# A change to a kernel

A Trainium2 kernel in Tile for eight cores. Each change is traced through the code before it is run; then its result is given, and at the end why.

## The inputs

From the reference program:

~~~python
kernel_name = 'mk_seq_postln_d1_jaxref_r4_55e439'
~~~

The reference program's inputs, by name, type and shape, before any split over the cores:

~~~text
L0_attn_x: bfloat16 [2, 2048, 256]
L0_attn_Wq: bfloat16 [1024, 256]
L0_attn_Wk: bfloat16 [1024, 256]
L0_attn_Wv: bfloat16 [256, 256]
L0_attn_Wdl: bfloat16 [192, 256]
L0_attn_Wdt: bfloat16 [16, 256]
L0_attn_Wout: bfloat16 [256, 256]
L0_attn_A_log: bfloat16 [16]
L0_attn_dt_bias: bfloat16 [16]
L0_attn_Lp: bfloat16 [16, 12]
L0_attn_ln_g: bfloat16 [256]
L0_attn_ln_b: bfloat16 [256]
L0_ffn_wf: bfloat16 [256, 256]
L0_ffn_uf: bfloat16 [256, 256]
L0_ffn_bf: bfloat16 [256]
L0_ffn_wi: bfloat16 [256, 256]
L0_ffn_ui: bfloat16 [256, 256]
L0_ffn_bi: bfloat16 [256]
L0_ffn_wc: bfloat16 [256, 256]
L0_ffn_uc: bfloat16 [256, 256]
L0_ffn_bc: bfloat16 [256]
L0_ffn_wo: bfloat16 [256, 256]
L0_ffn_uo: bfloat16 [256, 256]
L0_ffn_bo: bfloat16 [256]
L0_ffn_in_c: bfloat16 [256]
~~~

## The kernel

This version passes the check below.

~~~python
import ml_dtypes
import numpy as np
import concourse.bass as bass
from concourse import mybir
from concourse.kernels.custom_comms.mesh import tile_mesh_allgather_device
from concourse.libnrt import PhysicalAddress, get_dma_mask_from_physical
from concourse.libnrt_rust import logical_to_physical_core_id
BF = mybir.dt.bfloat16
F32 = mybir.dt.float32
AF = mybir.ActivationFunctionType
ALU = mybir.AluOpType
GROUPS = [list(range(8))]
NODES = [32, 16, 8, 4, 2, 1]
KOFF = [0, 32, 48, 56, 60, 62]
def input_shard_spec():
    return {"L0_attn_x": (None, ("core_a", "core_b", "hbm"), None)}
def core_address(logical, arm):
    return PhysicalAddress.from_phys(logical_to_physical_core_id(logical, arm.node_id_4), node_id=arm.node_id_4)
def _const_table():
    tau = np.arange(128)
    ident = np.eye(128, dtype=np.float32)
    mr = np.zeros((128, 64), np.float32)
    ml = np.zeros((128, 64), np.float32)
    for l in range(1, 7):
        for t in range(128):
            k = KOFF[l - 1] + ((t % 64) >> l)
            if t & (1 << (l - 1)):
                mr[t, k] = 1.0
            else:
                ml[t, k] = 1.0
    id64 = (np.arange(64)[None, :] == (tau % 64)[:, None]).astype(np.float32)
    deltas = []
    for l in range(1, 8):
        half = 1 << (l - 1)
        d = np.zeros((128, 128), np.float32)
        for t in range(128):
            m = ((t >> l) << l) + half
            if t & half:
                d[m : t + 1, t] = 1.0
            else:
                d[t + 1 : m, t] = 1.0
        deltas.append(d)
    deltas.append((tau[:, None] <= tau[None, :]).astype(np.float32))
    deltas.append((tau[:, None] > tau[None, :]).astype(np.float32))
    deltas.append(np.ones((128, 128), np.float32))
    return np.concatenate([ident, mr, ml, id64] + deltas, axis=1).astype(ml_dtypes.bfloat16)
SOURCES = [[0, 2, 4, 6], [0, 1, 4, 5], [0, 1, 2, 3]]
def _rank_table():
    tab = np.zeros((8, 20), np.float32)
    for p in range(8):
        tab[p, 0:8] = np.arange(8) < p
        for l, srcs in enumerate(SOURCES):
            for j, r in enumerate(srcs):
                tab[p, 8 + 4 * l + j] = 0.0 if r < p and (r >> l) == (p >> l) ^ 1 else -30000.0
    return tab
def kernel(tc, ins, outs):
    nc = tc.nc
    out = outs[0]
    I = {k[3:]: v for k, v in ins.items()}
    pid = nc.sync.partition_id()
    ctab = nc.inline_tensor(_const_table(), name="ctab")
    rtab = nc.inline_tensor(_rank_table(), name="rtab")
    NCT = 128 + 64 * 3 + 1280
    with (
        tc.sbuf_pool(name="sb", bufs=1) as sb,
        tc.sbuf_pool(name="wk", bufs=2) as wk,
        tc.psum_pool(name="pa", bufs=4) as pap,
        tc.psum_pool(name="pb", bufs=4) as pbp,
    ):
        def pm():
            return pap.tile([128, 512], F32, name="ma", tag="a")
        def pf():
            return pbp.tile([128, 512], F32, name="mb", tag="b")
        def pta():
            return pap.tile([128, 1024], BF, name="ta", tag="a")
        def ptb():
            return pbp.tile([128, 1024], BF, name="tb", tag="b")
        x_nat = sb.tile([128, 4, 256], BF, name="x_nat")
        ct = sb.tile([128, NCT], BF, name="ct")
        xT = sb.tile([128, 2, 512], BF, name="xT")
        wdT = sb.tile([128, 2, 208], BF, name="wdT")
        wvT = sb.tile([128, 2, 256], BF, name="wvT")
        wkT = sb.tile([128, 2, 1024], BF, name="wkT")
        wqT = sb.tile([128, 2, 1024], BF, name="wqT")
        woT = sb.tile([128, 2, 256], BF, name="woT")
        fT = sb.tile([128, 8, 2, 256], BF, name="fT")
        wdt_n = sb.tile([16, 256], BF, name="wdt_n")
        wdl_n = sb.tile([96, 2, 256], BF, name="wdl_n")
        bc_small = sb.tile([128, 16 + 16 + 192], BF, name="bc_small")
        gb = sb.tile([128, 2, 256], BF, name="gb")
        rm = sb.tile([128, 20], F32, name="rm")
        suf = sb.tile([128, 8, 16], F32, name="suf")
        nc.vector.memzero(suf[:, 7, :])
        vec = sb.tile([8, 128], BF, name="vec")
        bo = sb.tile([128, 256], BF, name="bo")
        nc.gpsimd.memzero(bo[:])
        nc.scalar.dma_start(out=x_nat[:], in_=I["attn_x"][:, :, :].rearrange("b (c p) d -> p (b c) d", p=128))
        nc.scalar.dma_start(out=wdt_n[:], in_=I["attn_Wdt"][:, :])
        nc.scalar.dma_start(out=wdl_n[:], in_=I["attn_Wdl"][:, :].rearrange("(o p) d -> p o d", p=96))
        nc.sync.dma_start(out=ct[:, 0:128], in_=ctab[:, 0:128])
        nc.sync.dma_start_transpose(out=wkT[:], in_=I["attn_Wk"][:, :])
        nc.sync.dma_start_transpose(out=wvT[:], in_=I["attn_Wv"][:, :])
        nc.sync.dma_start_transpose(out=wqT[:], in_=I["attn_Wq"][:, :])
        nc.sync.dma_start(out=ct[:, 128:], in_=ctab[:, 128:])
        nc.sync.dma_start(out=rm[:], in_=rtab[bass.ds(pid, 1), :].squeeze(0).partition_broadcast(128))
        nc.scalar.dma_start(out=bc_small[:, 0:16], in_=I["attn_A_log"][:].partition_broadcast(128))
        nc.scalar.dma_start(out=bc_small[:, 16:32], in_=I["attn_dt_bias"][:].partition_broadcast(128))
        nc.scalar.dma_start(out=bc_small[:, 32:224], in_=I["attn_Lp"][:, :].flatten().partition_broadcast(128))
        for i, nm in enumerate(["ffn_bf", "ffn_bi", "ffn_bc", "ffn_in_c"]):
            nc.gpsimd.dma_start(out=vec[2 * i : 2 * i + 2, :], in_=I[nm][:].rearrange("(k p) -> k p", p=128))
        nc.gpsimd.dma_start(out=bo[0:1, :], in_=I["ffn_bo"][:].unsqueeze(0))
        nc.gpsimd.dma_start(out=gb[:, 0, :], in_=I["attn_ln_g"][:].partition_broadcast(128))
        nc.gpsimd.dma_start(out=gb[:, 1, :], in_=I["attn_ln_b"][:].partition_broadcast(128))
        ident = ct[:, 0:128]
        mr = ct[:, 128:192]
        ml = ct[:, 192:256]
        id64 = ct[:, 256:320]
        def delta(i):
            return ct[:, 320 + 128 * i : 448 + 128 * i]
        ones1 = sb.tile([128, 128], BF, name="ones1")
        nc.gpsimd.memset(ones1[:], 1.0)
        warm = sb.tile([128, 512], BF, name="warm")
        nc.vector.memzero(warm[:])
        pw = pm()
        for i in range(7):
            nc.tensor.matmul(pw[:], lhsT=warm[:, 0:128], rhs=warm[:], start=True, stop=True)
        mrx = sb.tile([128, 64, 16], BF, name="mrx")
        mlx = sb.tile([128, 64, 16], BF, name="mlx")
        nc.gpsimd.tensor_copy(out=mlx[:], in_=ml.unsqueeze(2).broadcast_to([128, 64, 16]))
        nc.gpsimd.tensor_copy(out=mrx[:], in_=mr.unsqueeze(2).broadcast_to([128, 64, 16]))
        s7 = sb.tile([128, 4, 8, 2, 16], BF, name="s7")
        s8 = sb.tile([128, 2, 8, 2, 16], BF, name="s8")
        sl = sb.tile([128, 2, 3, 8, 2, 16], BF, name="sl")
        nc.vector.memzero(s7[:])
        nc.vector.memzero(s8[:])
        nc.vector.memzero(sl[:])
        mhalf = sb.tile([128, 4], F32, name="mhalf")
        nc.vector.memset(mhalf[:], -0.5)
        xr = sb.tile([128, 2, 2, 64, 16], BF, name="xr")
        xl = sb.tile([128, 2, 2, 64, 16], BF, name="xl")
        nc.vector.memzero(xr[:, :, :, 63, :])
        nc.vector.memzero(xl[:, :, :, 63, :])
        w = sb.tile([128, 4, 2, 512], BF, name="w")
        y0 = sb.tile([128, 4, 256], BF, name="y0")
        y7 = sb.tile([128, 4, 256], BF, name="y7")
        y8 = sb.tile([128, 2, 256], BF, name="y8")
        y9 = sb.tile([128, 4, 3, 256], BF, name="y9")
        nc.vector.memzero(y7[0:64])
        def ord5(ap):
            return ap.rearrange("p t (c two b q) -> p t b two c q", b=2, two=2, c=2)
        def hv(ap):
            return ap.rearrange("p (q two d) -> p two q d", two=2, d=16)
        zdt = sb.tile([128, 1, 64], F32, name="zdt")
        zl = sb.tile([128, 12, 64], F32, name="zl")
        dtp = sb.tile([128, 64], F32, name="dtp")
        sp = sb.tile([128, 12, 64], BF, name="sp")
        g = sb.tile([128, 64], F32, name="g")
        gs = sb.tile([128, 2, 64], BF, name="gs")
        e = sb.tile([128, 10, 64], BF, name="e")
        a = sb.tile([128, 8, 64], BF, name="a")
        send = sb.tile([128, 288], BF, name="send")
        xrT = sb.tile([128, 4, 8, 128], BF, name="xrT")
        xlT = sb.tile([128, 4, 8, 128], BF, name="xlT")
        ev, av = ord5(e[:]), ord5(a[:])
        def build(eng, dst, src, mk, c):
            for l in range(6):
                n, k0 = NODES[l], KOFF[l]
                eng.tensor_mul(
                    out=dst[:, c, :, k0 : k0 + n, :],
                    in0=src[:, l, c * 32 : c * 32 + 32].rearrange("p (two u) -> p two u", two=2).unsqueeze(2).broadcast_to([128, 2, n, 16]),
                    in1=mk[:, k0 : k0 + n, :].unsqueeze(1).broadcast_to([128, 2, n, 16]))
        def masks(c, b, src, dst, eng):
            t = ptb()
            for pr in range(8):
                nc.tensor.transpose(t[:, pr * 128 : pr * 128 + 128], src[:, c, :, :, b * 8 + pr].rearrange("p two k -> p (two k)"), ident)
            o = dst[:, 2 * b + c].rearrange("p a b -> p (a b)")
            if eng is nc.scalar:
                return nc.scalar.copy(out=o, in_=t[:])
            return eng.tensor_copy(out=o, in_=t[:])
        with tc.manual_schedule(engines={mybir.EngineType.PE, mybir.EngineType.Pool}):
            dg = sb.tile([128, 64, 64], BF, name="dg")
            qT = sb.tile([128, 8, 512], BF, name="qT")
            kT = sb.tile([128, 8, 512], BF, name="kT")
            kn = sb.tile([128, 4, 1024], BF, name="kn")
            v = sb.tile([128, 4, 256], BF, name="v")
            v9 = sb.tile([128, 4, 256], BF, name="v9")
            v8 = sb.tile([128, 2, 256], BF, name="v8")
            v7 = sb.tile([64, 4, 256], BF, name="v7")
            every = sb.tile([128, 8, 288], BF, name="every")
            av9 = sb.tile([128, 3, 4, 16], BF, name="av9")
            xb = sb.tile([128, 4, 256], F32, name="xb")
            def diag(c):
                nc.gpsimd.tensor_mul(
                    out=dg[:, c * 32 : c * 32 + 32, :],
                    in0=id64.unsqueeze(1).broadcast_to([128, 32, 64]),
                    in1=sp[:, 0, c * 32 : c * 32 + 32].unsqueeze(2).broadcast_to([128, 32, 64]))
            def vscale(eng, dst, bc, typ, ps=slice(0, 128)):
                n = ps.stop - ps.start
                eng.tensor_mul(out=hv(dst), in0=hv(v[ps, bc, :]), in1=ev[ps, typ, bc // 2, :, bc % 2].unsqueeze(3).broadcast_to([n, 2, 8, 16]))
            def ktp(pr):
                p = pm()
                for dk in range(2):
                    nc.tensor.matmul(p[:], lhsT=wkT[:, dk, pr * 128 : pr * 128 + 128], rhs=xT[:, dk, :], start=dk == 0, stop=dk == 1)
                if pr in (2, 3, 4, 5):
                    nc.vector.tensor_copy(out=kT[:, pr, :], in_=p[:])
                else:
                    nc.scalar.copy(out=kT[:, pr, :], in_=p[:])
            def qtp(pr):
                p = pm()
                for dk in range(2):
                    nc.tensor.matmul(p[:], lhsT=wqT[:, dk, pr * 128 : pr * 128 + 128], rhs=xT[:, dk, :], start=dk == 0, stop=dk == 1)
                nc.scalar.activation(out=qT[:, pr, :], in_=p[:], func=AF.Copy, scale=0.125)
            t = ptb()
            for dk in range(2):
                for bc in range(4):
                    nc.tensor.transpose(t[:, dk * 512 + bc * 128 : dk * 512 + bc * 128 + 128], x_nat[:, bc, dk * 128 : dk * 128 + 128], ident)
            nc.vector.tensor_copy(out=xT[:].rearrange("p a b -> p (a b)"), in_=t[:])
            t = ptb()
            for dk in range(2):
                nc.tensor.transpose(t[:, dk * 208 : dk * 208 + 16], wdt_n[:, dk * 128 : dk * 128 + 128], ident[0:16, 0:16])
                for o in range(2):
                    nc.tensor.transpose(t[:, dk * 208 + 16 + o * 96 : dk * 208 + 112 + o * 96], wdl_n[:, o, dk * 128 : dk * 128 + 128], ident[0:96, 0:96])
            nc.vector.tensor_copy(out=wdT[:].rearrange("p a b -> p (a b)"), in_=t[:, 0:416])
            aexp = sb.tile([128, 16], F32, name="aexp")
            nc.scalar.activation(out=aexp[:], in_=bc_small[:, 0:16], func=AF.Exp)
            junk = sb.tile([128, 2], F32, name="junk")
            nc.scalar.activation(out=junk[:, 0:1], in_=aexp[:, 0:1], func=AF.Softplus)
            aneg = sb.tile([128, 2, 2, 2, 8], F32, name="aneg")
            for b in range(2):
                nc.vector.tensor_scalar_mul(out=aneg[:, :, :, b, :], in0=aexp[:].rearrange("p (q two) -> p two q", two=2).unsqueeze(1).broadcast_to([128, 2, 2, 8]), scalar1=-1.0)
            zv = ord5(zl[:])
            zd = ord5(zdt[:])
            ps4 = []
            for bc in range(4):
                b, c = bc // 2, bc % 2
                p = pf()
                ps4.append(p)
                for dk in range(2):
                    nc.tensor.matmul(p[:, 0:208], lhsT=xT[:, dk, bc * 128 : bc * 128 + 128], rhs=wdT[:, dk, :], start=dk == 0, stop=dk == 1)
                nc.vector.tensor_add(out=zd[:, 0, b, :, c, :], in0=p[:, 0:16].rearrange("p (q two) -> p two q", two=2), in1=bc_small[:, 16:32].rearrange("p (q two) -> p two q", two=2))
            nc.scalar.activation(out=dtp[:], in_=zdt[:, 0, :], func=AF.Softplus)
            for bc in range(4):
                b, c = bc // 2, bc % 2
                nc.vector.tensor_mul(
                    out=zv[:, 0:12, b, :, c, :].rearrange("p l two q -> p two q l"),
                    in0=ps4[bc][:, 16:208].rearrange("p (q two l) -> p two q l", two=2, l=12),
                    in1=bc_small[:, 32:224].rearrange("p (q two l) -> p two q l", two=2, l=12))
            nc.vector.tensor_mul(out=g[:], in0=dtp[:], in1=aneg[:].rearrange("p c t b q -> p (c t b q)"))
            nc.vector.tensor_copy(out=gs[:, 0], in_=g[:])
            nc.vector.tensor_sub(out=gs[:, 1], in0=g[:], in1=gs[:, 0])
            nc.scalar.activation(out=sp[:].rearrange("p a b -> p (a b)"), in_=zl[:].rearrange("p a b -> p (a b)"), func=AF.Softplus)
            nc.scalar.activation(out=junk[:, 1:2], in_=sp[:, 11, 63:64], func=AF.Exp)
            diag(0)
            for pr in range(7):
                ktp(pr)
            pe0 = pf()
            pe1 = pf()
            for l in range(7):
                o = pe0[:, l * 64 : l * 64 + 64]
                for hl in range(2):
                    nc.tensor.matmul(o, lhsT=delta(l), rhs=gs[:, hl], start=hl == 0, stop=hl == 1)
            for c, dm in ((1, 7), (0, 8)):
                o = pe0[:, 448:512].rearrange("p (c r) -> p c r", c=2)[:, c]
                for hl in range(2):
                    nc.tensor.matmul(o, lhsT=delta(dm), rhs=gs[:, hl].rearrange("p (c r) -> p c r", c=2)[:, c], start=hl == 0, stop=hl == 1)
            for ti, dm, c_in, c_out in ((0, 7, 0, 1), (1, 8, 1, 0)):
                o = pe1[:, ti * 64 : ti * 64 + 64]
                for hl in range(2):
                    nc.tensor.matmul(o, lhsT=delta(dm), rhs=gs[:, hl], start=hl == 0, stop=False)
                o2 = o.rearrange("p (c r) -> p c r", c=2)[:, c_out]
                for hl in range(2):
                    nc.tensor.matmul(o2, lhsT=delta(9), rhs=gs[:, hl].rearrange("p (c r) -> p c r", c=2)[:, c_in], start=False, stop=hl == 1)
            o = pe1[:, 128:160]
            for c in range(2):
                for hl in range(2):
                    nc.tensor.matmul(o, lhsT=delta(9), rhs=gs[:, hl].rearrange("p (c r) -> p c r", c=2)[:, c], start=c == 0 and hl == 0, stop=c == 1 and hl == 1)
            nc.scalar.activation(out=e[:, 0:8, :].rearrange("p a b -> p (a b)"), in_=pe0[:], func=AF.Exp)
            nc.scalar.activation(out=e[:, 8:10, :].rearrange("p a b -> p (a b)"), in_=pe1[:, 0:128], func=AF.Exp)
            ktp(7)
            nc.vector.tensor_mul(out=a[:], in0=sp[:, 1:9, :], in1=e[:, 0:8, :])
            build(nc.vector, xl, e, mlx, 0)
            build(nc.vector, xr, a, mrx, 0)
            for bc in range(4):
                p = pm()
                for dk in range(2):
                    nc.tensor.matmul(p[:, 0:256], lhsT=xT[:, dk, bc * 128 : bc * 128 + 128], rhs=wvT[:, dk, :], start=dk == 0, stop=dk == 1)
                nc.scalar.copy(out=v[:, bc, :], in_=p[:, 0:256])
            for b in range(2):
                vscale(nc.gpsimd, v8[:, b, :], 2 * b, 7)
            for bc in range(4):
                vscale(nc.gpsimd, v7[:, bc, :], bc, 6, slice(0, 64))
            for bc in range(4):
                t = pta()
                for pr in range(8):
                    nc.tensor.transpose(t[:, pr * 128 : pr * 128 + 128], kT[:, pr, bc * 128 : bc * 128 + 128], ident)
                if bc % 2:
                    nc.vector.tensor_copy(out=kn[:, bc, :], in_=t[:])
                else:
                    nc.scalar.copy(out=kn[:, bc, :], in_=t[:])
            for bc in range(4):
                vscale(nc.vector, v9[:, bc, :], bc, 9)
            for h2 in range(2):
                ps = slice(64 * h2, 64 * h2 + 64)
                nc.vector.tensor_copy(out=send[ps, 256:272], in_=pe1[ps, 128 + 16 * h2 : 144 + 16 * h2])
                nc.vector.tensor_sub(out=send[ps, 272:288], in0=pe1[ps, 128 + 16 * h2 : 144 + 16 * h2], in1=send[ps, 256:272])
            for pr in range(4):
                qtp(pr)
            for b in range(2):
                masks(0, b, xl, xlT, nc.vector)
            p9 = pf()
            for b in range(2):
                for pr in range(8):
                    for c in range(2):
                        bc = 2 * b + c
                        nc.tensor.matmul(p9[:, b * 256 + pr * 32 : b * 256 + pr * 32 + 32], lhsT=kn[:, bc, pr * 128 : pr * 128 + 128], rhs=v9[:, bc, pr * 32 : pr * 32 + 32], start=c == 0, stop=c == 1)
            for h2 in range(2):
                ps = slice(64 * h2, 64 * h2 + 64)
                nc.vector.tensor_copy(out=send[ps, 0:256].rearrange("p (d q) -> p q d", d=16), in_=p9[ps, :].rearrange("p (q two d) -> p two q d", two=2, d=16)[:, h2])
            tile_mesh_allgather_device(tc, every[:], send[:], "R p f -> S p R f", replica_groups=GROUPS)
            nc.sync.dma_start_transpose(out=woT[:], in_=I["attn_Wout"][:, :])
            for i, nm in enumerate(["wf", "wi", "wc", "wo", "uf", "ui", "uc", "uo"]):
                nc.sync.dma_start_transpose(out=fT[:, i, :, :], in_=I["ffn_" + nm][:, :])
            build(nc.gpsimd, xl, e, mlx, 1)
            diag(1)
            nc.gpsimd.tensor_add(out=xb[:], in0=x_nat[:], in1=gb[:, 1, :].unsqueeze(1).broadcast_to([128, 4, 256]))
            for b in range(2):
                masks(0, b, xr, xrT, nc.vector if b else nc.scalar)
            for pr in range(4, 8):
                qtp(pr)
            build(nc.vector, xr, a, mrx, 1)
            yas = [sb.tile([128, 2, 7, 256], BF, name="ya%d" % c) for c in range(2)]
            for c in range(2):
                nc.gpsimd.memzero(yas[c][:])
            def tiles(bc, pool=False):
                b, c = bc // 2, bc % 2
                sco = [pm(), pm()]
                for pr in range(8):
                    for blk in range(2):
                        op = slice(64 * blk, 64 * blk + 64)
                        tk = slice(bc * 128 + blk * 64, bc * 128 + blk * 64 + 64)
                        for par in range(2):
                            rp = slice(64 * par, 64 * par + 64)
                            nc.tensor.matmul(sco[par][op, pr * 64 : pr * 64 + 64], lhsT=kT[rp, pr, tk], rhs=qT[rp, pr, tk], start=True, stop=True)
                msk = [pm(), pm()]
                for pr in range(8):
                    for blk in range(2):
                        op = slice(64 * blk, 64 * blk + 64)
                        tb = slice(blk * 64, blk * 64 + 64)
                        for par in range(2):
                            rp = slice(64 * par, 64 * par + 64)
                            nc.tensor.matmul(msk[par][op, pr * 64 : pr * 64 + 64], lhsT=xlT[rp, bc, pr, tb], rhs=xrT[rp, bc, pr, tb], start=pr == 0, stop=False, skip_group_check=True)
                sc = []
                for par in range(2):
                    d0 = c * 32 + par * 16 + b * 8
                    nc.tensor.matmul(msk[par][:], lhsT=ident, rhs=dg[:, d0 : d0 + 8, :], start=False, stop=True, skip_group_check=True)
                    sc.append(wk.tile([128, 512], BF, name="sc"))
                    nc.scalar.copy(out=sc[par][:], in_=sco[par][:])
                yield
                nc.vector.tensor_mul(out=w[:, bc, 0, :], in0=msk[0][:], in1=sc[0][:])
                yield
                if pool:
                    mk = wk.tile([128, 512], BF, name="mk")
                    nc.scalar.copy(out=mk[:], in_=msk[1][:])
                    yield
                    nc.gpsimd.tensor_mul(out=w[:, bc, 1, :], in0=mk[:], in1=sc[1][:])
                else:
                    nc.vector.tensor_mul(out=w[:, bc, 1, :], in0=msk[1][:], in1=sc[1][:])
            def values(bc):
                pv = [pm(), pm()]
                for h in range(16):
                    for blk in range(2):
                        op = slice(64 * blk, 64 * blk + 64)
                        nc.tensor.matmul(pv[blk][op, h * 16 : h * 16 + 16], lhsT=w[op, bc, h % 2, (h // 2) * 64 : (h // 2) * 64 + 64], rhs=v[op, bc, h * 16 : h * 16 + 16], start=True, stop=True)
                for blk in range(2):
                    op = slice(64 * blk, 64 * blk + 64)
                    nc.scalar.copy(out=y0[op, bc, :], in_=pv[blk][op, 0:256])
            def level78(bc):
                q7 = pf()
                for pr in range(8):
                    nc.tensor.matmul(q7[64:128, pr * 32 : pr * 32 + 32], lhsT=qT[:, pr, bc * 128 + 64 : bc * 128 + 128], rhs=s7[:, bc, pr].rearrange("p a b -> p (a b)"), start=True, stop=True)
                nc.vector.tensor_mul(
                    out=hv(y7[64:128, bc, :]),
                    in0=hv(q7[64:128, 0:256]),
                    in1=av[64:128, 6, bc // 2, :, bc % 2].unsqueeze(3).broadcast_to([64, 2, 8, 16]))
                if bc % 2 == 1:
                    yield
                    b = bc // 2
                    q8 = pf()
                    for pr in range(8):
                        nc.tensor.matmul(q8[:, pr * 32 : pr * 32 + 32], lhsT=qT[:, pr, bc * 128 : bc * 128 + 128], rhs=s8[:, b, pr].rearrange("p a b -> p (a b)"), start=True, stop=True)
                    nc.vector.tensor_mul(
                        out=hv(y8[:, b, :]),
                        in0=hv(q8[:, 0:256]),
                        in1=av[:, 7, b, :, 1].unsqueeze(3).broadcast_to([128, 2, 8, 16]))
            x2 = sb.tile([128, 4, 256], BF, name="x2")
            x2T = sb.tile([128, 2, 512], BF, name="x2T")
            def stats(src, r):
                st = wk.tile([128, 6], F32, name="st")
                nc.vector.bn_stats(out=st[:], in_=src)
                yield
                mv = wk.tile([128, 2], F32, name="mv")
                nc.vector.bn_aggr(out=mv[:], in_=st[:])
                yield
                rs = wk.tile([128, 1], F32, name="rs")
                nc.vector.tensor_scalar_add(out=rs[:], in0=mv[:, 1:2], scalar1=1e-5)
                nc.gpsimd.tensor_tensor(out=rs[:], in0=rs[:], in1=mhalf[:, 0:1], op=ALU.pow)
                r[:] = [mv, rs]
            def finish(bc):
                b = bc // 2
                for hh in range(2):
                    p = pf()
                    pl = p[:, 0:384].rearrange("p (l q x) -> p l q x", l=3, q=4)
                    for pr in range(4):
                        nc.tensor.matmul(pl[:, :, pr, :], lhsT=qT[:, hh * 4 + pr, bc * 128 : bc * 128 + 128], rhs=sl[:, b, :, hh * 4 + pr].rearrange("p l a b -> p l (a b)"), start=True, stop=True)
                    nc.vector.tensor_mul(
                        out=y9[:, bc, :, hh * 128 : hh * 128 + 128].rearrange("p l (g d) -> p l g d", d=16),
                        in0=p[:, 0:384].rearrange("p (l g d) -> p l g d", l=3, d=16),
                        in1=av9[:, :, bc, hh * 8 : hh * 8 + 8].unsqueeze(3).broadcast_to([128, 3, 8, 16]))
                    yield
                srcs = [y0[:, bc], y7[:, bc]] + ([y8[:, b]] if bc % 2 else []) + [y9[:, bc, l] for l in range(3)]
                p = pf()
                for hf in range(2):
                    for i, s in enumerate(srcs):
                        nc.tensor.matmul(p[:, hf * 128 : hf * 128 + 128], lhsT=s[:, hf * 128 : hf * 128 + 128], rhs=ident, start=i == 0, stop=i == len(srcs) - 1)
                yT = wk.tile([128, 256], BF, name="yT")
                nc.scalar.copy(out=yT[:], in_=p[:, 0:256])
                yield
                po = pf()
                for hf in range(2):
                    nc.tensor.matmul(po[:, 0:256], lhsT=yT[:, hf * 128 : hf * 128 + 128], rhs=woT[:, hf, :], start=hf == 0, stop=False)
                nc.tensor.matmul(po[:, 0:256], lhsT=ident, rhs=x_nat[:, bc, :], start=False, stop=True)
                o = wk.tile([128, 256], F32, name="o")
                yield
                r = []
                yield from stats(po[:, 0:256], r)
                yield
                mv, rs = r
                nc.vector.scalar_tensor_tensor(out=o[:], in0=po[:, 0:256], scalar=mv[:, 0:1], in1=gb[:, 0, :], op0=ALU.subtract, op1=ALU.mult)
                yield
                nc.vector.scalar_tensor_tensor(out=o[:], in0=o[:], scalar=rs[:], in1=xb[:, bc, :], op0=ALU.mult, op1=ALU.add)
                yield
                yield from stats(o[:], r)
                yield
                mv, rs = r
                if bc % 2:
                    nc.vector.tensor_scalar(out=x2[:, bc, :], in0=o[:], scalar1=mv[:, 0:1], scalar2=rs[:], op0=ALU.subtract, op1=ALU.mult)
                else:
                    nm = wk.tile([128, 1], F32, name="nm")
                    nc.vector.scalar_tensor_tensor(out=nm[:], in0=mv[:, 0:1], scalar=-1.0, in1=rs[:], op0=ALU.mult, op1=ALU.mult)
                    nc.scalar.activation(out=x2[:, bc, :], in_=o[:], func=AF.Identity, scale=rs[:], bias=nm[:])
                yield
                t = ptb()
                for dk in range(2):
                    nc.tensor.transpose(t[:, dk * 128 : dk * 128 + 128], x2[:, bc, dk * 128 : dk * 128 + 128], ident)
                yield
                nc.scalar.activation(out=x2T[:, :, bc * 128 : bc * 128 + 128], in_=t[:, 0:256].rearrange("p (a b) -> p a b", a=2), func=AF.Copy)
            c1 = sb.tile([128, 2, 2, 128], BF, name="c1")
            c2 = sb.tile([128, 2, 2, 128], BF, name="c2")
            yo = sb.tile([128, 2, 2, 256], BF, name="yo")
            def ffn_step(c, step):
                tk = (2 * step + c) * 128
                pg = [pm(), pm()]
                bias = b6 if step else b60
                nc.tensor.matmul(pg[0][:], lhsT=ident, rhs=bias[:, 0:4].unsqueeze(2).broadcast_to([128, 4, 128]), start=True, stop=False, skip_group_check=True)
                nc.tensor.matmul(pg[1][:, 0:256], lhsT=ident, rhs=bias[:, 4:6].unsqueeze(2).broadcast_to([128, 2, 128]), start=True, stop=False, skip_group_check=True)
                def part(w0, rhs, last):
                    for q in range(3):
                        for mo in range(2):
                            c0 = (q % 2) * 256 + mo * 128
                            for k in range(2):
                                nc.tensor.matmul(pg[q // 2][:, c0 : c0 + 128], lhsT=fT[:, w0 + q, k, mo * 128 : mo * 128 + 128], rhs=rhs[:, k], start=False, stop=last and k == 1, skip_group_check=True)
                yield
                if step:
                    part(4, c1[:, c], False)
                    yield
                part(0, x2T[:, :, tk : tk + 128], True)
                yield
                fi = wk.tile([128, 2, 256], BF, name="fi")
                gg = wk.tile([128, 256], BF, name="gg")
                nc.scalar.activation(out=fi[:].rearrange("p a b -> p (a b)"), in_=pg[0][:], func=AF.Sigmoid)
                nc.scalar.activation(out=gg[:], in_=pg[1][:, 0:256], func=AF.Tanh)
                yield
                ig = wk.tile([128, 256], BF, name="ig")
                fc = wk.tile([128, 256], BF, name="fc")
                prev = c1[:, c] if step else c0b[:]
                nc.vector.tensor_mul(out=fc[:], in0=fi[:, 0, :], in1=prev.rearrange("p a b -> p (a b)"))
                yield
                nc.vector.tensor_mul(out=ig[:], in0=fi[:, 1, :], in1=gg[:])
                yield
                nc.vector.tensor_add(out=(c2 if step else c1)[:, c].rearrange("p a b -> p (a b)"), in0=ig[:], in1=fc[:])
            def ffn_out(c):
                os = [pf()[:, 0:256] for b in range(2)]
                for b in range(2):
                    bc = 2 * b + c
                    nc.tensor.matmul(os[b], lhsT=ones1[:], rhs=bo[:], start=True, stop=False)
                    for dk in range(2):
                        nc.tensor.matmul(os[b], lhsT=x2T[:, dk, bc * 128 : bc * 128 + 128], rhs=fT[:, 3, dk, :], start=False, stop=False)
                yield
                for b in range(2):
                    for mk in range(2):
                        nc.tensor.matmul(os[b], lhsT=c2[:, c, mk, :], rhs=fT[:, 7, mk, :], start=False, stop=mk == 1)
                yield
                hh = [wk.tile([128, 256], BF, name="hh") for b in range(2)]
                for b in range(2):
                    nc.scalar.activation(out=hh[b][:], in_=os[b], func=AF.Tanh)
                    yield
                r = [[], []]
                g = [stats(hh[b][:], r[b]) for b in range(2)]
                add = lambda b: nc.vector.tensor_add(out=hh[b][:], in0=hh[b][:], in1=x2[:, 2 * b + c, :])
                add(0)
                nx(g[0])
                add(1)
                nx(g[0])
                nx(g[0])
                nx(g[1])
                nx(g[1])
                nx(g[1])
                for b in range(2):
                    yield
                    mv, rs = r[b]
                    nc.vector.tensor_scalar(out=yo[:, c, b, :], in0=hh[b][:], scalar1=mv[:, 0:1], scalar2=rs[:], op0=ALU.subtract, op1=ALU.mult)
            ov = out[:, :, :].rearrange("b (r c p) d -> p r b c d", r=8, c=2, p=128)
            def store(c):
                ya = yas[c]
                for arm in tc.SwitchCoreId([mybir.EngineType.Pool, mybir.EngineType.SP]):
                    rank = arm.logical % 8
                    node = arm.logical - rank
                    root = core_address(node, arm)
                    if rank:
                        for b in range(2):
                            cc.remote_dma(
                                ya[:, b, rank - 1, :], yo[:, c, b, :], remote_sem=cc.sems[2 * c + b],
                                pid=root.pnc, routing_id=root.rid, dma_engine_mask=get_dma_mask_from_physical(arm.pa.phys, root.phys))
                    else:
                        n = sum(bin(get_dma_mask_from_physical(core_address(node + r, arm).phys, root.phys)).count("1") for r in range(1, 8))
                        cc.wait_entry_barrier(synchronizes=[ya[:]])
                        for b in range(2):
                            nc.sync.dma_start(out=ov[:, 0, b, c, :], in_=yo[:, c, b, :])
                        for b in range(2):
                            cc.wait_inc(cc.sems[2 * c + b], n, acquire=[ya[:, b]])
                            nc.sync.dma_start(out=ov[:, 1:8, b, c, :], in_=ya[:, b])
            f = [finish(bc) for bc in range(4)]
            def nx(gen, n=1):
                for i in range(n):
                    next(gen, None)
            def s7_mm(b):
                p = pf()
                for c in range(2):
                    bc = 2 * b + c
                    for pr in range(8):
                        nc.tensor.matmul(p[:, c * 256 + pr * 32 : c * 256 + pr * 32 + 32], lhsT=kn[0:64, bc, pr * 128 : pr * 128 + 128], rhs=v7[:, bc, pr * 32 : pr * 32 + 32], start=True, stop=True)
                return p
            def s7_out(b, p):
                for h2 in range(2):
                    ps = slice(64 * h2, 64 * h2 + 64)
                    nc.vector.tensor_copy(out=s7[ps, 2 * b : 2 * b + 2, :, h2, :].rearrange("p a q d -> p (a q) d"), in_=p[ps, :].rearrange("p (q two d) -> p two q d", two=2, d=16)[:, h2])
            def s8_all():
                p = pf()
                for b in range(2):
                    for pr in range(8):
                        nc.tensor.matmul(p[:, b * 256 + pr * 32 : b * 256 + pr * 32 + 32], lhsT=kn[:, 2 * b, pr * 128 : pr * 128 + 128], rhs=v8[:, b, pr * 32 : pr * 32 + 32], start=True, stop=True)
                for h2 in range(2):
                    ps = slice(64 * h2, 64 * h2 + 64)
                    nc.scalar.copy(out=s8[ps, :, :, h2, :].rearrange("p a q d -> p (a q) d"), in_=p[ps, :].rearrange("p (q two d) -> p two q d", two=2, d=16)[:, h2])
            tot = sb.tile([128, 8, 16], F32, name="tot")
            exx = sb.tile([128, 12, 16], F32, name="exx")
            cf = sb.tile([128, 12, 16], BF, name="cf")
            ts = sb.tile([128, 12, 256], BF, name="ts")
            def exponents():
                nc.vector.tensor_add(out=tot[:], in0=every[:, :, 256:272], in1=every[:, :, 272:288])
                nc.vector.tensor_mul(out=suf[:, 0:7, :], in0=tot[:, 1:8, :], in1=rm[:, 1:8].unsqueeze(2).broadcast_to([128, 7, 16]))
                for n in (1, 2, 4):
                    g8 = suf[:].rearrange("p (k two n) q -> p k two n q", two=2, n=n)
                    nc.vector.tensor_add(out=g8[:, :, 0], in0=g8[:, :, 0], in1=g8[:, :, 1, 0:1].broadcast_to([128, 4 // n, n, 16]))
                picks = [lambda t: t.rearrange("p (k two) q -> p k two q", two=2)[:, :, 0],
                         lambda t: t.rearrange("p (h two k) q -> p h two k q", h=2, two=2)[:, :, 0],
                         lambda t: t[:, 0:4]]
                for l in range(3):
                    split = (lambda t: t.rearrange("p (h k) q -> p h k q", h=2)) if l == 1 else (lambda t: t)
                    off = split(rm[:, 8 + 4 * l : 12 + 4 * l].unsqueeze(2))
                    src = picks[l](suf[:])
                    nc.vector.tensor_add(out=split(exx[:, 4 * l : 4 * l + 4]), in0=src, in1=off.broadcast_to(list(src.shape)))
            def scaled_states():
                for l in (2, 1, 0):
                    for h in range(2):
                        r0 = 4 * l + 2 * h
                        ra, rb = SOURCES[l][2 * h : 2 * h + 2]
                        nc.vector.tensor_mul(
                            out=ts[:, r0 : r0 + 2, :].rearrange("p r (d q) -> p r d q", d=16),
                            in0=every[:, ra : rb + 1 : rb - ra, 0:256].rearrange("p r (d q) -> p r d q", d=16),
                            in1=cf[:, r0 : r0 + 2].unsqueeze(2).broadcast_to([128, 2, 16, 16]))
            def combine(l):
                p = pf()
                for j in range(4):
                    nc.tensor.matmul(p[:, 0:256], lhsT=ident, rhs=ts[:, 4 * l + j, :], start=j == 0, stop=j == 3)
                for h2 in range(2):
                    ps = slice(64 * h2, 64 * h2 + 64)
                    src = p[ps, 0:256].rearrange("p (d b q) -> p b q d", d=16, b=2)
                    nc.scalar.copy(out=sl[ps, :, l, :, h2, :], in_=src)
            with tc.manual_schedule(engines={mybir.EngineType.PE, mybir.EngineType.Pool, mybir.EngineType.DVE, mybir.EngineType.Activation}):
                for b in range(2):
                    s7_out(b, s7_mm(b))
                exponents()
                s8_all()
                nx(tiles(0), 3)
                masks(1, 0, xr, xrT, nc.scalar)
                nc.scalar.activation(out=cf[:], in_=exx[:], func=AF.Exp)
                masks(1, 1, xr, xrT, nc.scalar)
                scaled_states()
                nx(tiles(2), 3)
                combine(2)
                combine(1)
                values(0)
                combine(0)
                nx(level78(0))
                for bc in range(4):
                    b, c = bc // 2, bc % 2
                    nc.vector.tensor_mul(
                        out=av9[:, :, bc, :].rearrange("p l (q two) -> p l two q", two=2),
                        in0=ord5(sp[:])[:, 9:12, b, :, c, :],
                        in1=ev[:, 8, b, :, c, :].unsqueeze(1).broadcast_to([128, 3, 2, 8]))
                masks(1, 0, xl, xlT, nc.scalar)
                nx(f[0], 2)
                masks(1, 1, xl, xlT, nc.scalar)
                nx(level78(2))
                values(2)
                nx(f[0])
                nc.scalar.activation(out=junk[:, 0:1], in_=y0[:, 2, 0:1], func=AF.Sigmoid)
                nx(f[2], 2)
            def bias0():
                p = pf()
                for q in range(3):
                    for mo in range(2):
                        for k in range(2):
                            nc.tensor.matmul(p[:, q * 2 + mo : q * 2 + mo + 1], lhsT=fT[:, 4 + q, k, mo * 128 : mo * 128 + 128], rhs=vecT[:, 6 + k : 7 + k], start=k == 0, stop=k == 1)
                nc.vector.tensor_add(out=b60[:], in0=p[:, 0:6], in1=b6[:, 0:6])
            vecT = sb.tile([128, 8], BF, name="vecT")
            b6 = vecT
            c0b = sb.tile([128, 2, 128], BF, name="c0b")
            b60 = sb.tile([128, 6], BF, name="b60")
            def vectors():
                t = ptb()
                nc.tensor.transpose(t[:, 0:8], vec[:], ident[0:8, 0:8])
                nc.scalar.copy(out=vecT[:], in_=t[:, 0:8])
                nc.gpsimd.tensor_copy(out=c0b[:], in_=vecT[:, 6:8].unsqueeze(2).broadcast_to([128, 2, 128]))
            tg = {bc: tiles(bc, True) for bc in (1, 3)}
            lg = {bc: level78(bc) for bc in (1, 3)}
            ctx = tc.collective(replica_groups=GROUPS, shared_outs=[y[:] for y in yas], sems=4)
            f00, f01, f10, f11 = ffn_step(0, 0), ffn_step(0, 1), ffn_step(1, 0), ffn_step(1, 1)
            with tc.manual_schedule(engines={mybir.EngineType.PE, mybir.EngineType.Pool, mybir.EngineType.DVE, mybir.EngineType.Activation}):
                vectors()
                nx(f[0])
                nx(tg[1])
                nx(f[0], 4)
                nx(tg[1])
                nx(tg[1])
                nx(f[2])
                nx(tg[1])
                nx(f[0])
                nx(f[1])
                nx(f[0])
                nx(f[1])
                nx(f[0])
                nx(lg[1])
                nx(f[0])
                nx(lg[1])
                nx(f[2])
                values(1)
                bias0()
                nx(tg[3])
                nx(f[0])
                nx(f[2], 4)
                nx(tg[3], 3)
                nx(f[1])
                nx(f[3], 2)
                nx(f[2])
                nx(f[0], 2)
                nx(f[1])
                nx(f[1])
                nx(lg[3], 2)
                values(3)
                nx(f[1])
                nx(f[2])
                nx(f[1])
                nx(f[2])
                nx(f[1])
                nx(f[2])
                nx(f00, 3)
                nx(f[1], 2)
                nx(f[3])
                nx(f[2])
                nx(f[1])
                nx(f01)
                nx(f[3])
                nx(f00)
                nx(f[1])
                nx(f00, 2)
                nx(f[2], 2)
                nx(f[3])
                nx(f01)
                nx(f[3], 2)
                nx(f[1])
                nx(f[3])
                nx(f01)
                nx(f[1], 2)
                nx(f10)
                nx(f01)
                nx(f10)
                cc = ctx.__enter__()
                nx(f[3])
                nx(f01)
                nx(f[3])
                nx(f01)
                nx(f[3], 2)
                nx(f01)
                nx(f10)
                o0, o1 = ffn_out(0), ffn_out(1)
                nx(o0)
                nx(f11)
                nx(o0)
                nx(f10, 2)
                nx(f[3])
                nx(f10)
                nx(f[3])
                nx(f11)
                nx(o0)
                nx(f[3])
                nx(o0)
                nx(f11)
                nx(o0)
                nx(o1)
                nx(o0)
                nx(f11, 4)
                nx(o0)
                store(0)
                nx(o1, 6)
                store(1)
            ctx.__exit__(None, None, None)
~~~

## The check

Each version is built for the chip and then run in the instruction-level simulator with its race detector on. The run must end, and the outputs must be finite and agree with the reference within bounds. A version can fail by a data race, a semaphore race, a deadlock, NaN or inf, wrong values, a read of memory that it has not written, or a refusal by the build. The simulator fills memory that was never written with NaN and refuses most reads of bytes that still belong to an earlier tile. Tile gives a tile its slot at its first write; tiles of one tag take their slots in the order in which the code first writes them, while other ready work may be reordered; a deadlock over slots is found when the kernel is built.

## Change 1, to the kernel above

~~~diff
--- before.py
+++ after.py
@@ -621,12 +621,9 @@
                         in1=ev[:, 8, b, :, c, :].unsqueeze(1).broadcast_to([128, 3, 2, 8]))
                 masks(1, 0, xl, xlT, nc.scalar)
                 nx(f[0], 2)
-                masks(1, 1, xl, xlT, nc.scalar)
+                nx(f[2], 2)
                 nx(level78(2))
                 values(2)
-                nx(f[0])
-                nc.scalar.activation(out=junk[:, 0:1], in_=y0[:, 2, 0:1], func=AF.Sigmoid)
-                nx(f[2], 2)
             def bias0():
                 p = pf()
                 for q in range(3):
@@ -643,48 +640,54 @@
                 nc.tensor.transpose(t[:, 0:8], vec[:], ident[0:8, 0:8])
                 nc.scalar.copy(out=vecT[:], in_=t[:, 0:8])
                 nc.gpsimd.tensor_copy(out=c0b[:], in_=vecT[:, 6:8].unsqueeze(2).broadcast_to([128, 2, 128]))
-            tg = {bc: tiles(bc, True) for bc in (1, 3)}
+            tg = {1: tiles(1), 3: tiles(3, True)}
             lg = {bc: level78(bc) for bc in (1, 3)}
             ctx = tc.collective(replica_groups=GROUPS, shared_outs=[y[:] for y in yas], sems=4)
             f00, f01, f10, f11 = ffn_step(0, 0), ffn_step(0, 1), ffn_step(1, 0), ffn_step(1, 1)
             with tc.manual_schedule(engines={mybir.EngineType.PE, mybir.EngineType.Pool, mybir.EngineType.DVE, mybir.EngineType.Activation}):
+                nx(tg[1])
+                nx(f[0])
+                nx(tg[1], 2)
+                nx(f[2])
+                masks(1, 1, xl, xlT, nc.scalar)
+                nx(f[1], 2)
                 vectors()
                 nx(f[0])
-                nx(tg[1])
-                nx(f[0], 4)
-                nx(tg[1])
-                nx(tg[1])
-                nx(f[2])
-                nx(tg[1])
-                nx(f[0])
-                nx(f[1])
-                nx(f[0])
-                nx(f[1])
-                nx(f[0])
                 nx(lg[1])
                 nx(f[0])
                 nx(lg[1])
                 nx(f[2])
                 values(1)
+                nx(f[0])
+                nx(f[2])
+                nx(f[0])
+                nx(f[2])
+                nx(f[0])
+                nx(f[2])
+                nx(tg[3])
+                nx(f[2])
+                nx(f[0])
+                nx(f[1])
+                nx(f[0])
+                nx(tg[3], 3)
+                nx(f[0], 2)
+                nx(f[3], 2)
+                nx(f[2])
                 bias0()
-                nx(tg[3])
-                nx(f[0])
-                nx(f[2], 4)
-                nx(tg[3], 3)
-                nx(f[1])
-                nx(f[3], 2)
-                nx(f[2])
+                nx(f[0])
+                nx(lg[3])
+                nx(f[2])
+                nx(f[1])
+                nx(lg[3])
+                nx(f[1])
+                nx(f[2])
+                nx(f[1])
+                nx(f[2])
+                nx(f[1])
                 nx(f[0], 2)
-                nx(f[1])
-                nx(f[1])
-                nx(lg[3], 2)
                 values(3)
                 nx(f[1])
-                nx(f[2])
-                nx(f[1])
-                nx(f[2])
-                nx(f[1])
-                nx(f[2])
+                nc.scalar.activation(out=junk[:, 0:1], in_=y0[:, 2, 0:1], func=AF.Sigmoid)
                 nx(f00, 3)
                 nx(f[1], 2)
                 nx(f[3])
@@ -695,23 +698,23 @@
                 nx(f00)
                 nx(f[1])
                 nx(f00, 2)
+                nx(f10)
                 nx(f[2], 2)
                 nx(f[3])
                 nx(f01)
+                nx(f[1])
                 nx(f[3], 2)
-                nx(f[1])
+                nx(f[1], 2)
                 nx(f[3])
                 nx(f01)
-                nx(f[1], 2)
-                nx(f10)
                 nx(f01)
                 nx(f10)
                 cc = ctx.__enter__()
-                nx(f[3])
+                nx(f[3], 2)
                 nx(f01)
                 nx(f[3])
                 nx(f01)
-                nx(f[3], 2)
+                nx(f[3])
                 nx(f01)
                 nx(f10)
                 o0, o1 = ffn_out(0), ffn_out(1)
~~~

### Trace

1. The diff, in order.
 - First manual block: `masks(1, 1, xl, xlT, nc.scalar)`, one `nx(f[0])` and the `junk` Sigmoid leave; `nx(f[2], 2)` moves ahead of `nx(level78(2))`. Touches xlT[:,3], y9[:,2], tag b, `junk`.
 - `tg`: tiles(1) loses `pool=True`; tiles(3) keeps it. Touches `mk` and w[:,1,1].
 - Second block, first part: tiles(1), `masks(1,1,xl)`, f[1], `vectors()`, `bias0()`, tiles(3), level78(3) and the `f` steps are reordered; the Sigmoid lands after `values(3)`. Touches tags a, b, sc, st, mv, rs, yT, o.
 - Second block, second part: `nx(f10)` comes earlier, and f[1] and f[3] steps shift around `ctx.__enter__()`.

2. Generator lengths. `finish` takes 15 nexts: 1-2 y9; 3 yT; 4 po; 5 bn_stats; 6 bn_aggr; 7 rs; 8 and 9 o; 10-12 second stats; 13 x2; 14 transpose; 15 x2T. `tiles` takes 3 nexts without pool, 4 with. `level78` takes 2 for odd bc. `ffn_step` takes 6 at step 0 and 7 at step 1.

3. Does every generator still finish? New cumulative positions:
 - tg[1]: 1, then `nx(tg[1], 2)` gives 3, complete for the non-pool form. tg[3]: 1, then `nx(tg[3], 3)` gives 4, complete.
 - f[0]: 2 in the first block, then 3, 4, 5, 6, 7, 8, 9, 10, 12, 13, 15.
 - f[2]: 2, then 3, 4, 5, 6, 7, 8, 9, 10, 11, 12, the unchanged `nx(f[2])` 13, and `nx(f[2], 2)` 15.
 - f[1]: 2, 3, 4, 5, 6, 7; 8 after `values(3)`; 10; 11; 12; 13; 15.
 - f[3]: 2, 3, 4, 5, 7, 8; after the enter 10, 11, 12; later 13, 14, 15.
 - f00 3, 4, 6; f01 1, 2, 3, 4, then 5, 6, 7; f10 1, 2, 3, then 5, 6; f11 and o0/o1 as before, 7 each.
 No tail is left unissued.

4. Is any read ahead of its writer? tiles(1) reads xlT and xrT at bc 1: `masks(1, 0, xl, ...)` and `masks(1, 0, xr, ...)` remain in the first block. tiles(3) reads index 2*1+1 = 3: xrT[3] comes from `masks(1, 1, xr, ...)` in the first block, and xlT[3] from the moved `masks(1, 1, xl, ...)`, which precedes `nx(tg[3])`. The source half of xl comes from `build(nc.gpsimd, xl, e, mlx, 1)` long before.

5. `f[2]` nexts 1-2 now precede level78(2) and values(2). They read qT, sl and av9 only; the `combine` calls and the av9 loop over all four bc stand above. Next 3 sums `srcs` with y0[:,2] and y7[:,2]; it is issued in the second block, after `values(2)` and `nx(level78(2))`.

6. f[0] next 3 moves after `nx(tg[1])`: values(0) and level78(0) are done. f[1] next 3 needs y0[1], y7[1], y8[0] and y9[1]: both `nx(lg[1])`, `values(1)` and `nx(f[1], 2)` precede it. f[3] next 3 needs y0[3], y7[3] and y8[1]: both `nx(lg[3])` and `values(3)` precede it, and values(3) follows the Pool product that ends tg[3].

7. FFN inputs. b60 comes from `bias0()`, which follows `vectors()`, and the first f00 next is later than both. f00's part reads x2T at bc 0, complete at f[0] 15. f01's third next reads tk=(2+0)*128=256, bc 2, after `nx(f[2], 2)`. f10's second next reads tk=128, bc 1; f[1] reaches 15 at the new `nx(f[1], 2)`, before it. f01's second next reads c1[:,0], written by f00's sixth. f11's second and third nexts follow f10 6 and f[3] 15. o0 reads bc 0 and 2, c2[:,0] after f01 7; o1 reads bc 1 and 3, complete by then. These orders hold.

8. Could tag a, 4 slots, form a cycle? tiles(1) takes 4 tiles; the two sco are freed by the sc copies in the same next, the msk by its two DVE products, and `values(1)` follows. tiles(3) takes 4 after that, and is finished before `values(3)`. f00 holds 2 until its sigmoid/tanh. The earlier f10 makes f01's 2 plus f10's 2 live together: exactly 4, with f00's released at its third next. f11 asks for 2 only after f01 4 and f10 3. Each release lies earlier in program order than the write that needs it.

9. Tag b, 4 slots. `po` lives from next 4 to next 8. po of f[0] and of f[2] overlap, with q7/q8 temporaries beside them; both are released before f[1] next 3. po of f[1] overlaps q8 and f[0]'s transpose; po of f[3] overlaps the transposes of f[2] and f[1]. At the end os takes 2 and f[3]'s transpose 1. The peak is 3, and even a strict rotation of four never reaches a live po.

10. The wk tags with 2 slots are tighter. `o`: f[0] and f[2] hold both; f[1] writes at 8, after f[0]'s 13; f[3] writes at 8, after f[2]'s 13. `mv`: f0 6, f2 6, f0 11 (the first freed at f0 8), f2 11 (f2 8), f1 6 (f0 13), f1 11 (f2 13), f3 6 (f1 8; f1 13 has passed too), f3 11. `rs`: f0 7, f2 7, f0 12 after f0 9, f2 12 after f2 9, f1 7 after f0 13, f1 12 after f2 13, f3 7 after f1 9, and on. `st`: f2 10 and f1 5 overlap, the two only. `yT`: f0 3 and f2 3 overlap, and both next 4s precede f1 3. `sc`: two per tiles call, calls never overlapping. Never a third live tile, so no slot cycle arises between the in-order engines.

11. Is the new tiles(1) path legal? `nc.vector.tensor_mul(out=w[:, bc, 1, :], in0=msk[1][:], in1=sc[1][:])` has one PSUM input and one SBUF input on VectorE. The Trainium skill allows at most one tensor input from PSUM for a VectorE instruction, and this has one. The bf16 rounding through `mk` drops out, so values move only slightly, towards fp32.

12. The moved Sigmoid reads y0[:,2,0:1], written by `values(2)`, and writes `junk`, which nobody consumes. It affects table loading time only.

13. `ctx.__enter__()` still follows the yas memzeros and precedes both stores; `store` and its semaphore counts are untouched. The collective's internals are left out; nothing printed about them changes except which f[3] steps stand around the enter. Dependencies between engines on changed tiles are drawn by the framework from accesses, so here a plain data race between engines on them needs an untracked access, and no such access is added.

14. Weighing: all reads trace to earlier writers, and slot use stays within 4 and 2. The riskiest new access is tiles(3)'s read of xlT[:,3] after the mask moved across blocks; it is closed by `masks(1, 1, xl, xlT, nc.scalar)` standing before `nx(tg[3])`. The next riskiest is the early f10, filling tag a exactly. A pass is forecast.

Verdict before the run: it passes the check (chance of passing: 92 in 100).

### Result

The version passed the check.

## Why change 1 passed

A near version read memory that it had not written, or went out of bounds:

~~~text
concourse.bass_interp.WorkerFailure: Worker process crashed during simulation: 1 (exit code 1), 2 (exit code 1), 3 (exit code 1), 4 (exit code 1), 5 (exit code 1), 6 (exit code 1), 7 (exit code 1), 8 (exit code 1)
Worker 1 raised RuntimeError: Attempt to read data for sbuf tensor w_174 (id: 33) accessed memory that's uninitialized
(The other workers' errors are in this exception's `raised`, and on stderr.)
~~~

From that version to this one:

~~~diff
--- before.py
+++ after.py
@@ -641,5 +641,5 @@
                 nc.scalar.copy(out=vecT[:], in_=t[:, 0:8])
                 nc.gpsimd.tensor_copy(out=c0b[:], in_=vecT[:, 6:8].unsqueeze(2).broadcast_to([128, 2, 128]))
-            tg = {bc: tiles(bc, True) for bc in (1, 3)}
+            tg = {1: tiles(1), 3: tiles(3, True)}
             lg = {bc: level78(bc) for bc in (1, 3)}
             ctx = tc.collective(replica_groups=GROUPS, shared_outs=[y[:] for y in yas], sems=4)
~~~

The place that could most easily break is the count of nexts on `tg[1]`. The reordered second block advances it by `nx(tg[1])` and `nx(tg[1], 2)`, three in all, where the old block made four.

With `pool` true, `tiles` yields three times. Its fourth next issues `nc.gpsimd.tensor_mul(out=w[:, bc, 1, :], in0=mk[:], in1=sc[1][:])`. With `pool` false it yields twice, and the third next issues `nc.vector.tensor_mul(out=w[:, bc, 1, :], in0=msk[1][:], in1=sc[1][:])`. The line `tg = {1: tiles(1), 3: tiles(3, True)}` therefore lets three nexts finish bc 1, while `nx(tg[3])` and `nx(tg[3], 3)` give bc 3 its four.

The near version differs only in that line and keeps `tiles(bc, True)` for both. Its third next on bc 1 stops after the `mk` copy, and the Pool product is never traced. `values(1)` then reads `w[op, bc, h % 2, ...]` for odd h, which nothing wrote. The message names `w_174` as uninitialized and gives no slice; bc 1, half 1 is the only part of `w` that the near version leaves unwritten.

The deciding rule comes from the code: an instruction behind a yield exists only if that next is made.

On a chip. No chip run of this version is shown, and a pass in the simulator leaves that open.

The trace in hindsight. The forecast was right. Steps 2 and 3 decide it: `tiles` takes "3 nexts without pool, 4 with", tg[1] gets 3 and tg[3] gets 4. Step 6 adds that both `nx(lg[1])` and `values(1)` precede f[1] next 3. A recount of the positions of `f`, the FFN generators and `o0`/`o1` agrees with the trace.

Step 8 credits the earlier f10 with making f01's 2 and f10's 2 live together, but the old order did that too: its first `nx(f10)` already stood before f01's fourth next.

The result settles, for the build and the simulator, the slot questions of steps 8 to 10. Step 13 rested on the left-out internals of the collective. Step 14 ranked the `xlT[:,3]` read as riskiest; the near run shows the finish of tg[1] before `values(1)` as the narrower place, which step 3 had already closed.

To carry over. When a schedule driven by generators is reordered and a generator's variant changes, recount its yields against the nexts made before the first reader of what its last stretch writes.
